# A change to a kernel

A Trainium2 kernel in raw Bass. Each change is traced through the code before it is run; then its result is given, and at the end why.

## The inputs

From the reference program:

~~~python
kernel_name = 'mk_cond_seq_d2_seqx_r4_63f1ce'
~~~

The reference program's inputs, by name, type and shape:

~~~text
x: float32 [64, 64, 256]
cond_256: float32 [64, 64]
L0_cond_attn_gamma_w: float32 [256, 64]
L0_cond_attn_beta_w: float32 [256, 64]
L0_cond_W_q: float32 [256, 256]
L0_cond_W_k: float32 [256, 256]
L0_cond_W_v: float32 [256, 256]
L0_cond_W_o: float32 [256, 256]
L0_cond_attn_alpha_w: float32 [256, 64]
L0_cond_ffn_gamma_w: float32 [256, 64]
L0_cond_ffn_beta_w: float32 [256, 64]
L0_cond_gate_w: float32 [1024, 256]
L0_cond_hidden_w: float32 [1024, 256]
L0_cond_out_w: float32 [256, 1024]
L0_cond_out_b: float32 [256]
L0_cond_ffn_alpha_w: float32 [256, 64]
L1_cond_weight: float32 [256]
L1_cond_bias: float32 [256]
L1_cond_lin_w: float32 [256, 64]
L1_cond_lin_b: float32 [256]
~~~

## The kernel

This version passes the check below. Parts that the changes do not touch are left out, as marked.

~~~python
from contextlib import ExitStack
import numpy as np
import concourse.bass as bass
from concourse import mybir
F32, F32R, BF16, I32 = mybir.dt.float32, mybir.dt.float32r, mybir.dt.bfloat16, mybir.dt.int32
ALU, ACT, AX = mybir.AluOpType, mybir.ActivationFunctionType, mybir.AxisListType
P = 128
B, L, D = 64, 64, 256
HEADS, DH = 16, 16
DT = 64
HID = 4 * D
KD = D // P
SEQ = 8
TOK = SEQ * L
GROUPS = B // SEQ
TT = TOK // P
G = 2
J = 4
CH = HID // P
# ... lines 20 to 33 stand in the diff
    c[p, C_ID + p] = 1
    c[p, C_PAR + (p // DH) % 2] = 1
    c[p, C_NEG + p % J] = -1
    for e in range(2):
# ... lines 38 to 50 stand in the diff
        def sem(name):
# ... lines 52 to 57 stand in the diff
        wo = sb("wo", [P, 2, KD, D], F32R)
        gh = sb("gh", [P, 2, KD, 2 * HID], F32R)
        wout = sb("wout", [P, 2, CH, D], F32R)
        outb = sb("outb", [P, KD])
        tabs = sb("tabs", [P, len(TABLES), KD, B])
        w2 = sb("w2", [P, D])
# ... lines 64 to 77 left out
        work_b = sb("work_b", [P, KD, TOK])
        work_c = sb("work_c", [P, 2, TOK])
        work_d = sb("work_d", [P, KD, TOK])
        os_ = sb("os", [P, 2, G, TOK], F32R)
        x2 = sb("x2", [P, KD, TOK])
        x2s = sb("x2s", [P, 2, KD, TOK], F32R)
        act_t = sb("act_t", [P, 2, TOK])
        hs = sb("hs", [P, 2, 2, TOK], F32R)
        final = sb("final", [P, TT, D])
        shift = sb("shift", [P, TT, D])
# ... lines 88 to 94 stand in the diff
        ident = cst[:, C_ID:C_ID + P]
        setup_area = pt[0:DT].rearrange("p b j q -> p (b j q)")
        n_tab = len(TABLES) * D
        tabw = setup_area[:, 0:n_tab].rearrange("p (t n) -> p t n", n=D)
        linw = setup_area[:, n_tab:n_tab + D]
        cond = setup_area[:, n_tab + D:n_tab + D + B]
        lnw_b, lnb_b, linb_b = final[:, 0, :], final[:, 1, :], final[:, 2, :]
# ... lines 102 to 114 stand in the diff
                  "rb_mm", "gate_mm", "hidden_mm", "out_mm", "ft_mm"))
        k_ready, q_ready, v_ready, max_ready, negmax_ready, p_ready = map(
            sem, ("k_ready", "q_ready", "v_ready", "max_ready", "negmax_ready", "p_ready"))
        norm1_steps, xs_scaled, xn_gamma, xn_beta, xs_hi, xs_lo = map(
            sem, ("norm1_steps", "xs_scaled", "xn_gamma", "xn_beta", "xs_hi", "xs_lo"))
        o_steps, o_hi, o_lo, x2_steps, sq_ready, x2_gamma = map(
            sem, ("o_steps", "o_hi", "o_lo", "x2_steps", "sq_ready", "x2_gamma"))
# ... lines 122 to 135 stand in the diff
                cols = slice(HID * h, HID * h + HID)
                chunks.append((ktiles(ghT)[:, k, cols], gh[:, 0, k, cols], gh[:, 1, k, cols]))
        for h in range(2):
            cs = slice(CH // 2 * h, CH // 2 * h + CH // 2)
            chunks.append((ktiles(outT)[:, cs], wout[:, 0, cs], wout[:, 1, cs]))
        def stage_view(n):
            flat = stage[n % 2][:, :, :].rearrange("p a n -> p (a n)")
# ... lines 143 to 150 stand in the diff
            if m is not None:
                return tabs[:, t, m, bass.ds(g * SEQ, SEQ)].unsqueeze(2).to_broadcast([P, SEQ, L])
# ... lines 153 to 173 stand in the diff
                    sp.wait_ge(xt_mm, g)
                sp.dma_start(xtok[:, :, :], x_v[g]).then_inc(ld_x, 16)
            def load_res(g):
                if later(g):
                    sp.wait_ge(x2_steps, 2 * g)
# ... lines 179 to 185 stand in the diff
            def move_pairs(g):
                sp.wait_ge(k_ready, 3 * g + 1)
                for j in range(J):
                    r = slice(32 * j, 32 * j + 32)
                    sp.dma_start(kpair[r, :, j, :], kTb[r, :, :]).then_inc(kpair_moved, 16)
                sp.wait_ge(q_ready, 3 * g + 1)
                for j in range(J):
# ... lines 193 to 221 stand in the diff
                load_x(i + 1)
                load_res(i)
                if first:
# ... lines 225 to 231 left out
                step(i)
            load_res(GROUPS - 1)
            store(GROUPS - 3)
# ... lines 235 to 253 stand in the diff
                    pe.wait_ge(p_ready, 4 * g)
                for k in range(KD):
                    for t in range(TT):
                        last = nc.tensor.transpose(banks[:, 4 + k, P * t:P * t + P],
                                                   xtok[:, t, P * k:P * k + P], ident)
                last.then_inc(xt_mm, 1)
            def project_qk(g, which, done):
                for m in range(G):
                    c = D * which + P * m
                    for n, (k, a, b) in enumerate(passes):
                        if b and m == 0:
                            pe.wait_ge(xs_lo, g + 1)
                        last = mm(banks[:, 4 + m, :], wqk[:, a, k, c:c + P], xs[:, b, k, :],
# ... lines 267 to 271 left out
            def q_proj(g):
                pe.wait_ge(k_ready, 3 * g + 3)
                project_qk(g, 0, q_mm)
# ... lines 275 to 280 stand in the diff
                            wcols = wv[:, k, :].rearrange("p (j e d) -> p j e d", e=2, d=DH)[:, :, e, :]
                            last = mm(banks[64 * e:64 * e + 64, 6 + b // 4, P * (b % 4):P * (b % 4) + P],
                                      xn[:, k, L * b:L * b + L], wcols, start=(k == 0), stop=(k == KD - 1))
                last.then_inc(v_mm, 1)
            def scores_for_max(g, n):
# ... lines 286 to 291 left out
                h, base = n // 2, 6 - 2 * (n % 2)
# ... lines 293 to 328 left out
            def o_proj(g):
                pe.wait_ge(o_hi, 2 * g + 2)
                pe.wait_ge(o_lo, 2 * g + 2)
                for m in range(KD):
                    for n, (k, a, b) in enumerate(passes):
                        last = mm(banks[:, 6 + m, :], wo[:, a, k, P * m:P * m + P], os_[:, b, k, :],
                                  start=(n == 0), stop=(n == 5))
                last.then_inc(op_mm, 1)
            def square_sums(g):
# ... lines 338 to 367 stand in the diff
                pe.wait_ge(h_hi, CH * f + c + 1)
                pe.wait_ge(h_lo, CH * f + c + 1)
                for m in range(KD):
                    for a, b in ((0, 0), (1, 0), (0, 1)):
                        last = mm(banks[:, m, :], wout[:, a, c, P * m:P * m + P], hs[:, c % 2, b, :],
# ... lines 373 to 394 stand in the diff
                if fed:
                    gate_hidden(f, 0)
# ... lines 397 to 426 left out
                if fed:
                    gate_hidden(f, 6)
                if more:
# ... lines 430 to 463 stand in the diff
            def cut_hi(n):
                act.wait_ge(ld_stage[n % 2], 16 * (n // 2 + 1))
                nc.scalar.activation(chunks[n][1], stage_view(n), ACT.Copy).then_inc(stage_hi, 1)
            def xs_split(g):
                act.wait_ge(xn_beta, g + 1)
                nc.scalar.activation(xs[:, 0], xn[:, :, :], ACT.Copy).then_inc(xs_hi, 1)
            def k_out(g):
                act.wait_ge(k_mm, g + 1)
                nc.scalar.activation(kTb[:, :, :], banks[:, 4:6, :], ACT.Copy).then_inc(k_ready, 1)
                for e in range(2):
                    nc.scalar.activation(kpar[:, :, :, e, :], by_seq(banks[:, 4:6, :]), ACT.Copy,
                                         scale=cst[:, C_PAR + e:C_PAR + e + 1]).then_inc(k_ready, 1)
            def v_out(g):
                act.wait_ge(v_mm, g + 1)
# ... lines 478 to 490 stand in the diff
                if c >= 2 or later(f):
                    act.wait_ge(out_mm, CH * f + c - 1)
                nc.scalar.activation(hs[:, c % 2, 0, :], act_t[:, c % 2, :], ACT.Copy).then_inc(h_hi, 1)
            def exp(g, n):
# ... lines 495 to 497 left out
                nc.scalar.activation(pt[:, b:b + 4].rearrange("p b j q -> p (b j q)"),
                                     banks[:, 4:6, :].rearrange("p k n -> p (k n)"), ACT.Exp,
                                     scale=SCALE).then_inc(p_ready, 1)
            def o_split(g, h):
                act.wait_ge(o_steps, 4 * g + 2 * h + 2)
                nc.scalar.activation(os_[:, 0, h, :], work_c[:, 1, :], ACT.Copy).then_inc(o_hi, 1)
            def square(g):
                act.wait_ge(x2_steps, 2 * g + 2)
# ... lines 506 to 513 stand in the diff
                    act.wait_ge(out_stored, 16 * f)
                nc.scalar.activation(final[:, :, :].rearrange("p t n -> p (t n)"),
                                     banks[:, 2:4, :].rearrange("p k n -> p (k n)"), ACT.Copy)\
                    .then_inc(x3_tok, 1)
# ... lines 518 to 576 stand in the diff
                head(i + 1)
            main(GROUPS - 1, more=False)
            copy_x3(GROUPS - 2)
# ... lines 580 to 590 stand in the diff
            def rsqrt(steps, n, v, y, t):
# ... lines 592 to 609 stand in the diff
                dve.wait_ge(tables_mm, 1)
# ... lines 611 to 616 stand in the diff
                V.tensor_tensor(cvec[0:B], cvec[0:B], lnb_b[0:B], ALU.add).then_inc(setup_dve, 1)
                dve.wait_ge(setup_dve, 3)
                V.tensor_tensor(cvec[0:B], cvec[0:B], lnw_b[0:B], ALU.mult).then_inc(setup_dve, 1)
# ... lines 620 to 629 stand in the diff
                    V.bn_stats(stat[:, 0, t, :], xtok[:, t, :]).then_inc(norm1_steps, 1)
                dve.wait_ge(norm1_steps, N1 * g + TT)
                V.memset(nt1[:, 2, :], 0.0)
                for t in range(TT):
                    V.bn_aggr(mv[:, 0, t, :], stat[:, 0, t, :]).then_inc(norm1_steps, 1)
# ... lines 635 to 664 left out
            def normalise(g, h):
                dve.wait_ge(den_mm, 2 * g + h + 1)
                V.reciprocal(work_c[:, 0, :], banks[:, 7, :]).then_inc(o_steps, 1)
                dve.wait_ge(o_steps, 4 * g + 2 * h + 1)
                dve.wait_ge(o_mm, 2 * g + h + 1)
                if h:
                    dve.wait_ge(o_hi, 2 * g + 1)
                    dve.wait_ge(o_lo, 2 * g + 1)
                V.tensor_tensor(work_c[:, 1, :], banks[:, 6, :], work_c[:, 0, :], ALU.mult).then_inc(o_steps, 1)
            def residual1(g):
                dve.wait_ge(op_mm, g + 1)
                dve.wait_ge(ld_res, 16 * g + 16)
                V.tensor_tensor(by_seq(work_b[:, :, :]), by_seq(banks[:, 6:8, :]), table(AA, g), ALU.mult)\
                    .then_inc(x2_steps, 1)
                dve.wait_ge(x2_steps, 2 * g + 1)
                V.tensor_tensor(x2[:, :, :], work_b[:, :, :], xres[:, :, :], ALU.add).then_inc(x2_steps, 1)
# ... lines 681 to 717 stand in the diff
                    V.bn_stats(stat[:, 1, t, :], final[:, t, :]).then_inc(ln_steps, 1)
                dve.wait_ge(ln_steps, LN * f + TT)
# ... lines 720 to 735 stand in the diff
            def main(g, fed=True, more=True, ln=True):
                f = g - 1
# ... lines 738 to 743 stand in the diff
                fill(1)
                max_over_keys(g, 2)
# ... lines 746 to 777 stand in the diff
                main(i)
# ... lines 779 to 791 stand in the diff
            def scale_x(g):
                pool.wait_ge(norm1_steps, N1 * g + N1)
                tt(xtok[:, :, :], xtok[:, :, :], nt1[:, 1, :].unsqueeze(2).to_broadcast([P, TT, D]),
                   ALU.mult).then_inc(xs_scaled, 1)
# ... lines 796 to 798 left out
            def xs_split(g):
                pool.wait_ge(xs_hi, g + 1)
                tt(xs[:, 1], xn[:, :, :], xs[:, 0].bitcast(F32), ALU.subtract).then_inc(xs_lo, 1)
            def o_split(g, h):
                pool.wait_ge(o_hi, 2 * g + h + 1)
                tt(os_[:, 1, h, :], work_c[:, 1, :], os_[:, 0, h, :].bitcast(F32), ALU.subtract).then_inc(o_lo, 1)
            def x2_by_gamma(g):
# ... lines 806 to 878 stand in the diff
        condT=np.asarray(cond_256).T,
        tabT=np.stack([layer0(t + "_w").T for t in TABLES], axis=1),
        linT=np.asarray(L1_cond_lin_w).T,
# ... lines 882 to 885 left out
        wvT=layer0("W_v").T,
        woT=layer0("W_o").T,
# ... lines 888 to 895 stand in the diff
    args = [nc.dram_tensor(k, a.shape, mybir.dt.from_np(a.dtype), kind="ExternalInput").ap()
            for k, a in arrays.items()]
# ... lines 898 to 901 left out
~~~

## The check

Each version is built for the chip and then run in the instruction-level simulator with its race detector on. The run must end, and the outputs must be finite and agree with the reference within bounds. A version can fail by a data race, a semaphore race, a deadlock, NaN or inf, wrong values, a read of memory that it has not written, or a refusal by the build. The simulator fills memory that was never written with NaN and refuses most reads of bytes that still belong to an earlier tile.

## Change 1, to the kernel above

~~~diff
--- before.py
+++ after.py
@@ -20,14 +20,15 @@
 SCALE = (HEADS / D) ** 0.5
 EPS_RMS, EPS_LN = 1e-6, 1e-5
 NEWTON = 3
-LD_CONST = 16 * 9
+LD_TABLE = 16 * 3
+LD_SHIFT = 16 * 5
 SETUP_TANH, SETUP_SHIFT = 1, 5
 ZEROED = 3
 RSQRT_MAGIC = float(0x5F3759DF)
 TABLES = ("attn_gamma", "attn_beta", "attn_alpha", "ffn_gamma", "ffn_beta", "ffn_alpha")
 GA, BA, AA, GF, BF, AF = range(6)
-C_ID, C_PAR, C_NEG, C_BLK, C_ONE, C_ROW = 0, 128, 130, 134, 166, 198
-C_END = C_ROW + TT * P
+C_ID, C_PAR, C_NEG, C_BLK, C_ONE, C_ROW, C_SEL = 0, 128, 130, 134, 166, 198, 202
+C_END = C_SEL + G * SEQ * 2
 def shape_constants():
     c = np.zeros((P, C_END), np.float32)
     p = np.arange(P)
@@ -38,13 +39,12 @@
         c[64 * e:64 * e + 64, C_BLK + DH * e:C_BLK + DH * e + DH] = 1
     c[:, C_ONE:C_ONE + 32] = 1
     for t in range(TT):
-        c[32 * t, C_ROW + P * t:C_ROW + P * t + P] = 1
-    sel = np.zeros((P, G * SEQ, 2, 64), np.float32)
+        c[32 * t, C_ROW + t] = 1
     for r in range(P):
-        sel[r, (r % 64) // J, r // 64, :] = 1
-    return c, sel.reshape(P, G * SEQ * P)
+        c[r, C_SEL + 2 * ((r % 64) // J) + r // 64] = 1
+    return c
 def build(nc, x, xT, condT, tabT, linT, linb, lnw, lnb, wqkT, wvT, woT, ghT, outT, outb_dram,
-          consts, sel_dram, out):
+          consts, out):
     with ExitStack() as ctx:
         def sb(name, shape, dt=F32):
             return ctx.enter_context(nc.sbuf_tensor(name, shape, dt))
@@ -52,6 +52,7 @@
             return ctx.enter_context(nc.semaphore(name))
         cst = sb("cst", [P, C_END])
         sel = sb("sel", [P, G * SEQ, P], BF16)
+        row = sb("row", [P, TT, P])
         identb = sb("identb", [P, 64], BF16)
         wqk = sb("wqk", [P, 2, KD, 2 * D], F32R)
         wv = sb("wv", [P, KD, D])
@@ -88,7 +89,7 @@
         stat = sb("stat", [P, 2, TT, 6])
         mv = sb("mv", [P, 2, TT, 2])
         nt1 = sb("nt1", [P, 3, TT])
-        nt3 = sb("nt3", [P, 4, TT])
+        nt3 = sb("nt3", [P, 3, TT])
         nt2 = sb("nt2", [P, 3, P])
         banks = ctx.enter_context(nc.psum_tensor("banks", [P, 8, 512], F32))
         shift_dram = nc.dram_tensor("shift_dram", [B, D], F32, kind="Internal").ap()
@@ -102,13 +103,14 @@
         cvec = final[:, 3, :]
         v_psum = banks[:, 6:8, :].rearrange("p k (b j d) -> p (k b) j d", b=4, d=DH)
         max_t = banks[:, 6, :].bitcast(BF16)[:, 0:L]
-        ld_const, ld_x, ld_res, ld_shift = map(sem, ("ld_const", "ld_x", "ld_res", "ld_shift"))
+        ld_tables, ld_wv, ld_lin, ld_x, ld_res, ld_shift = map(
+            sem, ("ld_tables", "ld_wv", "ld_lin", "ld_x", "ld_res", "ld_shift"))
         ld_stage = (sem("ld_stage0"), sem("ld_stage1"))
         kpair_moved, qpair_moved, out_stored, shift_stored = map(
             sem, ("kpair_moved", "qpair_moved", "out_stored", "shift_stored"))
-        zeroed = sem("zeroed")
-        tables_mm, tables_ready, identb_ready, setup_dve, setup_act = map(
-            sem, ("tables_mm", "tables_ready", "identb_ready", "setup_dve", "setup_act"))
+        zeroed, selectors_ready = sem("zeroed"), sem("selectors_ready")
+        tables_mm, shift_mm, tables_ready, identb_ready, setup_dve, setup_act = map(
+            sem, ("tables_mm", "shift_mm", "tables_ready", "identb_ready", "setup_dve", "setup_act"))
         stage_hi, stage_lo = sem("stage_hi"), sem("stage_lo")
         k_mm, q_mm, v_mm, s_mm, mt_mm, st_mm, den_mm, o_mm, xt_mm, op_mm, ss_mm, rb_mm, gate_mm, hidden_mm, out_mm, ft_mm = map(
             sem, ("k_mm", "q_mm", "v_mm", "s_mm", "mt_mm", "st_mm", "den_mm", "o_mm", "xt_mm", "op_mm", "ss_mm",
@@ -122,14 +124,12 @@
         norm2_steps, x2n_steps, x2s_hi, x2s_lo = map(
             sem, ("norm2_steps", "x2n_steps", "x2s_hi", "x2s_lo"))
         tanh_ready, h_steps, h_hi, h_lo = map(sem, ("tanh_ready", "h_steps", "h_hi", "h_lo"))
-        x2_kept, x3_steps, x3_tok, ln_steps, ln_scaled, final_steps = map(
-            sem, ("x2_kept", "x3_steps", "x3_tok", "ln_steps", "ln_scaled", "final_steps"))
+        x2_kept, x3_steps, x3_tok, ln_steps, final_steps = map(
+            sem, ("x2_kept", "x3_steps", "x3_tok", "ln_steps", "final_steps"))
         stage = (work_b, work_d)
         def ktiles(a):
             return a.rearrange("(k p) n -> p k n", p=P)
         chunks = [(ktiles(wqkT), wqk[:, 0], wqk[:, 1]), (ktiles(woT), wo[:, 0], wo[:, 1])]
-        sel_v = sel_dram.rearrange("p (h c m) -> h p c m", h=2, c=SEQ)
-        chunks += [(sel_v[h], sel[:, SEQ * h:SEQ * h + SEQ], None) for h in range(2)]
         EARLY = len(chunks)
         for k in range(KD):
             for h in range(2):
@@ -143,8 +143,8 @@
             shape = chunks[n][1].shape
             flat = flat[:, 0:int(np.prod(shape[1:]))]
             return flat if len(shape) == 2 else flat.rearrange("p (a n) -> p a n", a=shape[1])
-        def n_lo(n):
-            return sum(c[2] is not None for c in chunks[:n])
+        def cut_in_slot(c):
+            return range(EARLY + 2 * (c - 3), EARLY + 2 * (c - 2)) if 3 <= c <= 5 else ()
         def later(g):
             return not isinstance(g, int) or g > 0
         def table(t, g, m=None):
@@ -153,21 +153,23 @@
             return tabs[:, t, :, bass.ds(g * SEQ, SEQ)].unsqueeze(3).to_broadcast([P, KD, SEQ, L])
         def by_seq(ap):
             return ap.rearrange("p k (b t) -> p k b t", b=SEQ)
+        def by_token(ap):
+            return ap.rearrange("p (b t) -> p b t", b=SEQ)
         x_v = x.rearrange("(g c b) t f -> g (b t) c f", g=GROUPS, c=TT)
         out_v = out.rearrange("(g c b) t f -> g (b t) c f", g=GROUPS, c=TT)
         xT_v = xT.rearrange("(k p) (g n) -> g p k n", p=P, g=GROUPS)
         shift_v = shift_dram.rearrange("(g c b) f -> g b c f", g=GROUPS, c=TT)
         passes = [(k, a, b) for a, b in ((0, 0), (1, 0), (0, 1)) for k in range(KD)]
-        RS = 2 + 3 * NEWTON
-        N1, N2, LN = 2 * TT + 2 + RS, 1 + RS, 2 * TT + 2 + RS
+        RS = 1 + 3 * NEWTON
+        N1, N2, LN = 2 * TT + 2 + RS, 1 + RS, 2 * TT + 1 + RS
+        X3, FS = 2 * KD, 2 * TT
         block = ctx.enter_context(nc.Block())
         @block.sync
         def _(sp):
             def load_stage(n):
                 if n >= 2:
                     sp.wait_ge(stage_hi, n - 1)
-                    if n_lo(n - 1):
-                        sp.wait_ge(stage_lo, n_lo(n - 1))
+                    sp.wait_ge(stage_lo, n - 1)
                 sp.dma_start(stage_view(n), chunks[n][0]).then_inc(ld_stage[n % 2], 16)
             def load_x(g):
                 if later(g):
@@ -179,7 +181,7 @@
                 sp.dma_start(xres[:, :, :], xT_v[g]).then_inc(ld_res, 16)
             def load_shift(f):
                 if later(f):
-                    sp.wait_ge(final_steps, 2 * f)
+                    sp.wait_ge(final_steps, FS * f)
                 for b in range(2):
                     sp.dma_start(shift[64 * b:64 * b + 64, :, :],
                                  shift_v[f][b:b + 1].to_broadcast([L, TT, D])).then_inc(ld_shift, 16)
@@ -193,29 +195,30 @@
                     r = slice(32 * j, 32 * j + 32)
                     sp.dma_start(qpair[r, :, j, :], qT[r, :, :]).then_inc(qpair_moved, 16)
             def store(f):
-                sp.wait_ge(final_steps, 2 * f + 2)
+                sp.wait_ge(final_steps, FS * f + FS)
                 sp.dma_start(out_v[f], final[:, :, :]).then_inc(out_stored, 16)
             load_x(0)
-            sp.dma_start(cst[:, :], consts).then_inc(ld_const, 16)
-            sp.dma_start(cond, condT).then_inc(ld_const, 16)
-            sp.dma_start(tabw, tabT).then_inc(ld_const, 16)
-            sp.dma_start(linw, linT).then_inc(ld_const, 16)
-            for n in range(2):
-                load_stage(n)
+            sp.dma_start(tabw, tabT).then_inc(ld_tables, 16)
+            sp.dma_start(cond, condT).then_inc(ld_tables, 16)
+            sp.dma_start(cst[:, :], consts).then_inc(ld_tables, 16)
+            load_stage(0)
+            sp.dma_start(wv[:, :, :], ktiles(wvT)).then_inc(ld_wv, 16)
+            sp.dma_start(linw, linT).then_inc(ld_lin, 16)
             for dst, src in ((lnw_b, lnw), (lnb_b, lnb), (linb_b, linb)):
-                sp.dma_start(dst, src.to_broadcast([P, D])).then_inc(ld_const, 16)
-            sp.dma_start(outb[:, :], outb_dram).then_inc(ld_const, 16)
-            sp.dma_start(wv[:, :, :], ktiles(wvT)).then_inc(ld_const, 16)
-            for n in range(2, EARLY):
+                sp.dma_start(dst, src.to_broadcast([P, D])).then_inc(ld_lin, 16)
+            sp.dma_start(outb[:, :], outb_dram).then_inc(ld_lin, 16)
+            for n in range(1, EARLY + 2):
                 load_stage(n)
             sp.wait_ge(setup_dve, SETUP_SHIFT)
             sp.dma_start(shift_dram, cvec[0:B]).then_inc(shift_stored, 16)
             sp.wait_ge(zeroed, ZEROED)
             move_pairs(0)
+            load_stage(EARLY + 2)
+            load_stage(EARLY + 3)
+            load_x(1)
             load_res(0)
-            load_x(1)
             sp.wait_ge(shift_stored, 16)
-            for n in range(EARLY, len(chunks)):
+            for n in range(EARLY + 4, len(chunks)):
                 load_stage(n)
             move_pairs(1)
             def step(i, first=False):
@@ -235,19 +238,25 @@
             load_shift(GROUPS - 2)
             store(GROUPS - 2)
             load_shift(GROUPS - 1)
-            store(GROUPS - 1)
-            sp.wait_ge(out_stored, 16 * GROUPS)
+            for h in range(2):
+                tiles = slice(TT // 2 * h, TT // 2 * h + TT // 2)
+                sp.wait_ge(final_steps, FS * (GROUPS - 1) + TT + TT // 2 * (h + 1))
+                sp.dma_start(out_v[GROUPS - 1][:, tiles], final[:, tiles, :]).then_inc(out_stored, 16)
+            sp.wait_ge(out_stored, 16 * (GROUPS + 1))
         @block.tensor
         def _(pe):
             mm = nc.tensor.matmul
-            def setup():
-                pe.wait_ge(ld_const, LD_CONST)
+            def setup_tables():
+                pe.wait_ge(ld_tables, LD_TABLE)
                 for t in range(len(TABLES)):
                     for k in range(KD):
                         c = (t * KD + k) * B
-                        mm(banks[:, c // 512, c % 512:c % 512 + B], tabw[:, t, P * k:P * k + P], cond,
-                           start=True, stop=True)
-                mm(banks[0:B, 2, 0:D], cond, linw, start=True, stop=True).then_inc(tables_mm, 1)
+                        last = mm(banks[:, c // 512, c % 512:c % 512 + B], tabw[:, t, P * k:P * k + P], cond,
+                                  start=True, stop=True)
+                last.then_inc(tables_mm, 1)
+            def setup_shift():
+                pe.wait_ge(ld_lin, LD_SHIFT)
+                mm(banks[0:B, 2, 0:D], cond, linw, start=True, stop=True).then_inc(shift_mm, 1)
             def transpose_x(g):
                 pe.wait_ge(xs_scaled, g + 1)
                 if later(g):
@@ -275,6 +284,7 @@
             def v_proj(g):
                 if later(g):
                     pe.wait_ge(x2_steps, 2 * g)
+                    pe.wait_ge(norm2_steps, N2 * (g - 1) + 1)
                 for b in range(SEQ):
                     for k in range(KD):
                         for e in range(2):
@@ -338,30 +348,34 @@
                 pe.wait_ge(sq_ready, g + 1)
                 for t in range(TT):
                     for k in range(KD):
-                        last = mm(banks[32 * t:32 * t + 32, 0, 0:P], cst[:, C_ONE:C_ONE + 32],
+                        last = mm(banks[32 * t:32 * t + 32, 7, 0:P], cst[:, C_ONE:C_ONE + 32],
                                   work_c[:, k, P * t:P * t + P], start=(k == 0), stop=(k == KD - 1))
                 last.then_inc(ss_mm, 1)
             def spread_rms(g):
                 pe.wait_ge(norm2_steps, N2 * g + N2)
+                if later(g):
+                    pe.wait_ge(x3_steps, X3 * g - KD)
                 for t in range(TT):
-                    last = mm(banks[:, 1, P * t:P * t + P], cst[:, C_ROW + P * t:C_ROW + P * t + P],
-                              nt2[:, 1, :], start=True, stop=True)
+                    last = mm(banks[:, 1, P * t:P * t + P], row[:, t, :], nt2[:, 1, :], start=True, stop=True)
                 last.then_inc(rb_mm, 1)
-            def gate_hidden(f, c):
+            def gate_hidden(f, c, alternate=False):
+                base, back = (2 + 2 * (c % 2), 2) if alternate else (2, 1)
                 if c == 0:
-                    pe.wait_ge(x2s_hi, f + 1)
+                    pe.wait_ge(x2s_hi, KD * f + 1)
                     if later(f):
                         pe.wait_ge(x3_tok, f)
-                else:
-                    pe.wait_ge(h_steps, 2 * CH * f + 2 * c - 1)
+                elif c >= back:
+                    pe.wait_ge(h_steps, 2 * CH * f + 2 * (c - back) + 1)
                 for part, done in enumerate((gate_mm, hidden_mm)):
-                    if c and part:
-                        pe.wait_ge(h_steps, 2 * CH * f + 2 * c)
+                    if c >= back and part:
+                        pe.wait_ge(h_steps, 2 * CH * f + 2 * (c - back) + 2)
                     w = HID * part + P * c
                     for n, (k, a, b) in enumerate(passes):
-                        if c == 0 and part == 0 and n == 4:
-                            pe.wait_ge(x2s_lo, f + 1)
-                        last = mm(banks[:, 2 + part, :], gh[:, a, k, w:w + P], x2s[:, b, k, :],
+                        if c == 0 and part == 0 and n == 1:
+                            pe.wait_ge(x2s_hi, KD * f + KD)
+                        if c == 0 and part == 0 and n >= 4:
+                            pe.wait_ge(x2s_lo, KD * f + k + 1)
+                        last = mm(banks[:, base + part, :], gh[:, a, k, w:w + P], x2s[:, b, k, :],
                                   start=(n == 0), stop=(n == 5))
                     last.then_inc(done, 1)
             def ffn_out(f, c):
@@ -373,22 +387,24 @@
                                   start=(c == 0 and a == b == 0), stop=(c == CH - 1 and b == 1))
                 last.then_inc(out_mm, 1)
             def transpose_out(f):
-                pe.wait_ge(x3_steps, 3 * f + 3)
-                for t in range(TT):
-                    for k in range(KD):
+                for k in range(KD):
+                    pe.wait_ge(x3_steps, X3 * f + KD + k + 1)
+                    for t in range(TT):
                         c = 256 * (t % 2) + P * k
                         last = nc.tensor.transpose(banks[:, 2 + t // 2, c:c + P],
                                                    work_d[:, k, P * t:P * t + P], ident)
                 last.then_inc(ft_mm, 1)
             def head(g, norm2=True, ln=True):
+                if norm2:
+                    square_sums(g - 1)
                 k_proj(g)
                 if ln:
-                    transpose_out(g - 2)
-                if norm2:
-                    square_sums(g - 1)
+                    ffn_out(g - 2, CH - 1)
                 v_proj(g)
                 if norm2:
                     spread_rms(g - 1)
+                if ln:
+                    transpose_out(g - 2)
                 q_proj(g)
             def main(g, fed=True, more=True):
                 f = g - 1
@@ -430,34 +446,40 @@
                     transpose_x(g + 1)
                 if fed:
                     ffn_out(f, 5)
+                o_proj(g)
+                if fed:
                     gate_hidden(f, 7)
-                o_proj(g)
-                if fed:
                     ffn_out(f, 6)
-                    ffn_out(f, 7)
-            setup()
+            setup_tables()
             transpose_x(0)
-            pe.wait_ge(stage_lo, n_lo(EARLY))
-            pe.wait_ge(stage_hi, EARLY)
+            setup_shift()
+            pe.wait_ge(ld_wv, 16)
+            pe.wait_ge(stage_lo, 1)
+            pe.wait_ge(stage_hi, 1)
             head(0, norm2=False, ln=False)
+            pe.wait_ge(selectors_ready, 2)
+            pe.wait_ge(identb_ready, 2)
             main(0, fed=False)
             head(1, ln=False)
             pe.wait_ge(stage_hi, len(chunks))
-            pe.wait_ge(stage_lo, n_lo(len(chunks)))
+            pe.wait_ge(stage_lo, len(chunks))
             main(1)
             head(2)
             with pe.Fori(2, GROUPS - 1) as i:
                 main(i)
                 head(i + 1)
             main(GROUPS - 1, more=False)
+            square_sums(GROUPS - 1)
+            ffn_out(GROUPS - 2, CH - 1)
+            spread_rms(GROUPS - 1)
             transpose_out(GROUPS - 2)
-            square_sums(GROUPS - 1)
-            spread_rms(GROUPS - 1)
-            gate_hidden(GROUPS - 1, 0)
-            for c in range(1, CH):
-                gate_hidden(GROUPS - 1, c)
-                ffn_out(GROUPS - 1, c - 1)
-            ffn_out(GROUPS - 1, CH - 1)
+            for c in range(2):
+                gate_hidden(GROUPS - 1, c, alternate=True)
+            for c in range(2, CH):
+                gate_hidden(GROUPS - 1, c, alternate=True)
+                ffn_out(GROUPS - 1, c - 2)
+            for c in range(CH - 2, CH):
+                ffn_out(GROUPS - 1, c)
             transpose_out(GROUPS - 1)
         @block.scalar
         def _(act):
@@ -478,13 +500,13 @@
                 for e in range(2):
                     r = slice(64 * e, 64 * e + 64)
                     nc.scalar.activation(vblk[r, :, :, e, :], v_psum[r], ACT.Copy).then_inc(v_ready, 1)
-            def tanh(f, c):
+            def tanh(f, c, base=2):
                 act.wait_ge(gate_mm, CH * f + c + 1)
                 if c == 0 and later(f):
-                    act.wait_ge(x3_steps, 3 * f)
+                    act.wait_ge(x3_steps, X3 * f)
                 if c >= 2 or later(f):
                     act.wait_ge(h_lo, CH * f + c - 1)
-                nc.scalar.activation(act_t[:, c % 2, :], banks[:, 2, :], ACT.Tanh, scale=0.5)\
+                nc.scalar.activation(act_t[:, c % 2, :], banks[:, base, :], ACT.Tanh, scale=0.5)\
                     .then_inc(tanh_ready, 1)
             def hidden_hi(f, c):
                 act.wait_ge(h_steps, 2 * CH * f + 2 * c + 2)
@@ -506,8 +528,9 @@
                 act.wait_ge(o_lo, 2 * g + 2)
                 nc.scalar.activation(work_c[:, :, :], x2[:, :, :], ACT.Square).then_inc(sq_ready, 1)
             def x2_split(g):
-                act.wait_ge(x2n_steps, 2 * g + 2)
-                nc.scalar.activation(x2s[:, 0], work_b[:, :, :], ACT.Copy).then_inc(x2s_hi, 1)
+                for k in range(KD):
+                    act.wait_ge(x2n_steps, 2 * KD * g + KD + k + 1)
+                    nc.scalar.activation(x2s[:, 0, k], work_b[:, k, :], ACT.Copy).then_inc(x2s_hi, 1)
             def copy_x3(f):
                 act.wait_ge(ft_mm, f + 1)
                 if later(f):
@@ -518,59 +541,54 @@
             def keep_x2(f):
                 act.wait_ge(ft_mm, f)
                 nc.scalar.activation(work_d[:, :, :], x2[:, :, :], ACT.Copy).then_inc(x2_kept, 1)
-            def ln_scale(f):
-                act.wait_ge(ln_steps, LN * f + LN)
-                for t in range(TT):
-                    nc.scalar.activation(final[:, t, :], final[:, t, :], ACT.Identity, scale=nt3[:, 1, t:t + 1],
-                                         bias=nt3[:, 3, t:t + 1]).then_inc(ln_scaled, 1)
-            def feed(f, c):
-                tanh(f, c)
+            def feed(f, c, base=2):
+                tanh(f, c, base)
                 hidden_hi(f, c)
             def head(g, norm2=True, ln=True):
                 k_out(g)
+                v_out(g)
                 if ln:
                     copy_x3(g - 2)
-                v_out(g)
                 if norm2:
                     x2_split(g - 1)
                     keep_x2(g - 1)
-            def main(g, fed=True, more=True, ln=True):
+            def main(g, fed=True, more=True):
                 f = g - 1
                 def fill(c):
                     if fed:
                         feed(f, c)
+                    else:
+                        for n in cut_in_slot(c):
+                            cut_hi(n)
                 for c in range(4):
                     fill(c)
-                if ln:
-                    ln_scale(g - 2)
                 exp(g, 0)
                 fill(4)
                 exp(g, 1)
                 exp(g, 2)
+                o_split(g, 0)
                 fill(5)
-                o_split(g, 0)
                 exp(g, 3)
+                o_split(g, 1)
                 fill(6)
-                o_split(g, 1)
-                fill(7)
                 if more:
                     xs_split(g + 1)
+                if fed:
+                    tanh(f, 7)
                 square(g)
-            for n in range(2):
-                cut_hi(n)
+                if fed:
+                    hidden_hi(f, 7)
+            cut_hi(0)
+            xs_split(0)
+            cut_hi(1)
             act.wait_ge(setup_dve, SETUP_TANH)
             nc.scalar.activation(cvec[0:B], cvec[0:B], ACT.Tanh).then_inc(setup_act, 1)
-            for n in range(2, EARLY):
-                cut_hi(n)
-            xs_split(0)
             act.wait_ge(zeroed, ZEROED)
             head(0, norm2=False, ln=False)
-            for n in range(EARLY, len(chunks)):
-                cut_hi(n)
-            main(0, fed=False, ln=False)
+            main(0, fed=False)
             head(1, ln=False)
             act.wait_ge(shift_stored, 16)
-            main(1, ln=False)
+            main(1)
             head(2)
             with act.Fori(2, GROUPS - 1) as i:
                 main(i)
@@ -580,11 +598,8 @@
             x2_split(GROUPS - 1)
             keep_x2(GROUPS - 1)
             for c in range(CH):
-                feed(GROUPS - 1, c)
-                if c == 2:
-                    ln_scale(GROUPS - 2)
+                feed(GROUPS - 1, c, 2 + 2 * (c % 2))
             copy_x3(GROUPS - 1)
-            ln_scale(GROUPS - 1)
         @block.vector
         def _(dve):
             V = nc.vector
@@ -592,18 +607,17 @@
                 V.tensor_scalar(y.bitcast(I32), v.bitcast(I32), -0.5, RSQRT_MAGIC, ALU.mult, ALU.add)\
                     .then_inc(steps, 1)
                 dve.wait_ge(steps, n + 1)
-                V.tensor_scalar(v, v, -0.5, None, ALU.mult).then_inc(steps, 1)
-                dve.wait_ge(steps, n + 2)
                 for r in range(NEWTON):
                     V.tensor_tensor(t, y, y, ALU.mult).then_inc(steps, 1)
+                    dve.wait_ge(steps, n + 3 * r + 2)
+                    V.scalar_tensor_tensor(out=t, in0=t, scalar=-0.5, in1=v, op0=ALU.mult, op1=ALU.mult)\
+                        .then_inc(steps, 1)
                     dve.wait_ge(steps, n + 3 * r + 3)
-                    V.tensor_tensor(t, t, v, ALU.mult).then_inc(steps, 1)
-                    dve.wait_ge(steps, n + 3 * r + 4)
                     V.scalar_tensor_tensor(out=y, in0=t, scalar=1.5, in1=y, op0=ALU.add, op1=ALU.mult)\
                         .then_inc(steps, 1)
-                    dve.wait_ge(steps, n + 3 * r + 5)
-            def setup():
-                dve.wait_ge(ld_const, LD_CONST)
+                    dve.wait_ge(steps, n + 3 * r + 4)
+            def setup_tables():
+                dve.wait_ge(ld_tables, LD_TABLE)
                 for e in range(2):
                     V.tensor_copy(identb[64 * e:64 * e + 64, :], ident[64 * e:64 * e + 64, 64 * e:64 * e + 64])\
                         .then_inc(identb_ready, 1)
@@ -611,6 +625,9 @@
                 n = len(TABLES) * KD * B
                 V.tensor_copy(tabs[:, :, :, :].rearrange("p t k b -> p (t k b)"),
                               banks[:, 0:2, :].rearrange("p k n -> p (k n)")[:, 0:n]).then_inc(tables_ready, 1)
+            def setup_shift():
+                dve.wait_ge(ld_lin, LD_SHIFT)
+                dve.wait_ge(shift_mm, 1)
                 V.tensor_tensor(cvec[0:B], banks[0:B, 2, 0:D], linb_b[0:B], ALU.add).then_inc(setup_dve, 1)
                 V.tensor_tensor(w2[:, :], lnw_b, lnw_b, ALU.mult).then_inc(setup_dve, 1)
                 dve.wait_ge(setup_act, 1)
@@ -620,10 +637,9 @@
                 dve.wait_ge(setup_dve, 4)
                 V.tensor_tensor(cvec[0:B], cvec[0:B], lnb_b[0:B], ALU.add).then_inc(setup_dve, 1)
             def cut_lo(n):
-                if chunks[n][2] is not None:
-                    dve.wait_ge(stage_hi, n + 1)
-                    V.tensor_tensor(chunks[n][2], stage_view(n), chunks[n][1].bitcast(F32), ALU.subtract)\
-                        .then_inc(stage_lo, 1)
+                dve.wait_ge(stage_hi, n + 1)
+                V.tensor_tensor(chunks[n][2], stage_view(n), chunks[n][1].bitcast(F32), ALU.subtract)\
+                    .then_inc(stage_lo, 1)
             def norm1(g):
                 dve.wait_ge(ld_x, 16 * g + 16)
                 for t in range(TT):
@@ -681,37 +697,39 @@
             def norm2(g):
                 v, y, t = (nt2[:, i, :] for i in range(3))
                 dve.wait_ge(ss_mm, g + 1)
-                V.tensor_scalar(v, banks[:, 0, 0:P], 1.0 / D, EPS_RMS, ALU.mult, ALU.add).then_inc(norm2_steps, 1)
+                V.tensor_scalar(v, banks[:, 7, 0:P], 1.0 / D, EPS_RMS, ALU.mult, ALU.add).then_inc(norm2_steps, 1)
                 dve.wait_ge(norm2_steps, N2 * g + 1)
                 rsqrt(norm2_steps, N2 * g + 1, v, y, t)
             def scale_x2(g):
                 dve.wait_ge(x2_gamma, g + 1)
                 dve.wait_ge(rb_mm, g + 1)
-                V.tensor_tensor(work_b[:, :, :], work_b[:, :, :],
-                                banks[:, 1, :].unsqueeze(1).to_broadcast([P, KD, TOK]), ALU.mult)\
-                    .then_inc(x2n_steps, 1)
-                dve.wait_ge(x2n_steps, 2 * g + 1)
-                V.tensor_tensor(by_seq(work_b[:, :, :]), by_seq(work_b[:, :, :]), table(BF, g), ALU.add)\
-                    .then_inc(x2n_steps, 1)
-            def feed(f, c):
+                for k in range(KD):
+                    V.tensor_tensor(work_b[:, k, :], work_b[:, k, :], banks[:, 1, :], ALU.mult)\
+                        .then_inc(x2n_steps, 1)
+                for k in range(KD):
+                    dve.wait_ge(x2n_steps, 2 * KD * g + k + 1)
+                    V.tensor_tensor(by_token(work_b[:, k, :]), by_token(work_b[:, k, :]), table(BF, g, k), ALU.add)\
+                        .then_inc(x2n_steps, 1)
+            def feed(f, c, base=2):
                 a = act_t[:, c % 2, :]
                 dve.wait_ge(tanh_ready, CH * f + c + 1)
-                V.scalar_tensor_tensor(out=a, in0=a, scalar=1.0, in1=banks[:, 2, :], op0=ALU.add,
+                V.scalar_tensor_tensor(out=a, in0=a, scalar=1.0, in1=banks[:, base, :], op0=ALU.add,
                                        op1=ALU.mult).then_inc(h_steps, 1)
                 dve.wait_ge(h_steps, 2 * CH * f + 2 * c + 1)
                 dve.wait_ge(hidden_mm, CH * f + c + 1)
-                V.scalar_tensor_tensor(out=a, in0=a, scalar=0.5, in1=banks[:, 3, :], op0=ALU.mult,
+                V.scalar_tensor_tensor(out=a, in0=a, scalar=0.5, in1=banks[:, base + 1, :], op0=ALU.mult,
                                        op1=ALU.mult).then_inc(h_steps, 1)
             def residual2(f):
                 dve.wait_ge(out_mm, CH * f + CH)
+                dve.wait_ge(h_lo, CH * f + CH)
                 for m in range(KD):
                     V.scalar_tensor_tensor(
-                        out=act_t[:, m, :].rearrange("p (b t) -> p b t", b=SEQ),
-                        in0=banks[:, m, :].rearrange("p (b t) -> p b t", b=SEQ), scalar=outb[:, m:m + 1],
+                        out=by_token(act_t[:, m, :]), in0=by_token(banks[:, m, :]), scalar=outb[:, m:m + 1],
                         in1=table(AF, f, m), op0=ALU.add, op1=ALU.mult).then_inc(x3_steps, 1)
-                dve.wait_ge(x3_steps, 3 * f + 2)
                 dve.wait_ge(x2_kept, f + 1)
-                V.tensor_tensor(work_d[:, :, :], work_d[:, :, :], act_t[:, :, :], ALU.add).then_inc(x3_steps, 1)
+                for m in range(KD):
+                    dve.wait_ge(x3_steps, X3 * f + m + 1)
+                    V.tensor_tensor(work_d[:, m, :], work_d[:, m, :], act_t[:, m, :], ALU.add).then_inc(x3_steps, 1)
             def layernorm(f):
                 dve.wait_ge(x3_tok, f + 1)
                 for t in range(TT):
@@ -720,16 +738,25 @@
                 V.memset(nt3[:, 2, :], 0.0)
                 for t in range(TT):
                     V.bn_aggr(mv[:, 1, t, :], stat[:, 1, t, :]).then_inc(ln_steps, 1)
-                v, y, t, nb = (nt3[:, i, :] for i in range(4))
+                v, y, t = (nt3[:, i, :] for i in range(3))
                 dve.wait_ge(ln_steps, LN * f + 2 * TT)
                 V.tensor_scalar(v, mv[:, 1, :, 1], EPS_LN, None, ALU.add).then_inc(ln_steps, 1)
                 dve.wait_ge(ln_steps, LN * f + 2 * TT + 1)
                 rsqrt(ln_steps, LN * f + 2 * TT + 1, v, y, t)
-                V.scalar_tensor_tensor(out=nb, in0=mv[:, 1, :, 0], scalar=-1.0, in1=y, op0=ALU.mult,
-                                       op1=ALU.mult).then_inc(ln_steps, 1)
-            def head(g, norm2_=True):
+            def finish(f):
+                for t in range(TT):
+                    V.scalar_tensor_tensor(out=final[:, t, :], in0=final[:, t, :], scalar=mv[:, 1, t, 0:1],
+                                           in1=w2[:, :], op0=ALU.subtract, op1=ALU.mult).then_inc(final_steps, 1)
+                dve.wait_ge(ld_shift, 32 * f + 32)
+                for t in range(TT):
+                    dve.wait_ge(final_steps, FS * f + t + 1)
+                    V.scalar_tensor_tensor(out=final[:, t, :], in0=final[:, t, :], scalar=nt3[:, 1, t:t + 1],
+                                           in1=shift[:, t, :], op0=ALU.mult, op1=ALU.add).then_inc(final_steps, 1)
+            def head(g, norm2_=True, ln=True):
                 if norm2_:
                     norm2(g - 1)
+                if ln:
+                    residual2(g - 2)
                 if norm2_:
                     scale_x2(g - 1)
                 q_out(g)
@@ -738,6 +765,9 @@
                 def fill(c):
                     if fed:
                         feed(f, c)
+                    else:
+                        for n in cut_in_slot(c):
+                            cut_lo(n)
                 fill(0)
                 max_over_keys(g, 0)
                 max_over_keys(g, 1)
@@ -746,32 +776,32 @@
                 max_over_keys(g, 3)
                 fill(2)
                 negate_max(g)
+                fill(3)
+                fill(4)
                 if ln:
                     layernorm(g - 2)
+                normalise(g, 0)
+                if ln:
+                    finish(g - 2)
+                fill(5)
                 if more:
                     norm1(g + 1)
-                fill(3)
-                fill(4)
-                normalise(g, 0)
-                fill(5)
+                normalise(g, 1)
                 fill(6)
-                normalise(g, 1)
                 if more:
                     scale_xn(g + 1)
+                residual1(g)
                 fill(7)
-                residual1(g)
-                if fed:
-                    residual2(f)
             norm1(0)
-            setup()
-            for n in range(EARLY):
-                cut_lo(n)
+            setup_tables()
+            cut_lo(0)
+            dve.wait_ge(tables_ready, 1)
             scale_xn(0)
-            head(0, norm2_=False)
-            for n in range(EARLY, len(chunks)):
-                cut_lo(n)
+            cut_lo(1)
+            setup_shift()
+            head(0, norm2_=False, ln=False)
             main(0, fed=False, ln=False)
-            head(1)
+            head(1, ln=False)
             main(1, ln=False)
             head(2)
             with dve.Fori(2, GROUPS - 1) as i:
@@ -779,13 +809,17 @@
                 head(i + 1)
             main(GROUPS - 1, more=False)
             norm2(GROUPS - 1)
+            residual2(GROUPS - 2)
             scale_x2(GROUPS - 1)
             for c in range(CH):
-                feed(GROUPS - 1, c)
+                feed(GROUPS - 1, c, 2 + 2 * (c % 2))
                 if c == 1:
                     layernorm(GROUPS - 2)
+                if c == 3:
+                    finish(GROUPS - 2)
             residual2(GROUPS - 1)
             layernorm(GROUPS - 1)
+            finish(GROUPS - 1)
         @block.gpsimd
         def _(pool):
             tt = nc.gpsimd.tensor_tensor
@@ -806,73 +840,60 @@
                 pool.wait_ge(x2_steps, 2 * g + 2)
                 tt(by_seq(work_b[:, :, :]), by_seq(x2[:, :, :]), table(GF, g), ALU.mult).then_inc(x2_gamma, 1)
             def x2_split(g):
-                pool.wait_ge(x2s_hi, g + 1)
-                tt(x2s[:, 1], work_b[:, :, :], x2s[:, 0].bitcast(F32), ALU.subtract).then_inc(x2s_lo, 1)
+                for k in range(KD):
+                    pool.wait_ge(x2s_hi, KD * g + k + 1)
+                    tt(x2s[:, 1, k], work_b[:, k, :], x2s[:, 0, k].bitcast(F32), ALU.subtract).then_inc(x2s_lo, 1)
             def hidden_lo(f, c):
                 pool.wait_ge(h_hi, CH * f + c + 1)
                 tt(hs[:, c % 2, 1, :], act_t[:, c % 2, :], hs[:, c % 2, 0, :].bitcast(F32), ALU.subtract)\
                     .then_inc(h_lo, 1)
-            def finish(f):
-                pool.wait_ge(ln_scaled, TT * f + TT)
-                pool.wait_ge(ld_shift, 32 * f + 32)
-                tt(final[:, :, :], final[:, :, :], w2[:, :].unsqueeze(1).to_broadcast([P, TT, D]), ALU.mult)\
-                    .then_inc(final_steps, 1)
-                pool.wait_ge(final_steps, 2 * f + 1)
-                tt(final[:, :, :], final[:, :, :], shift[:, :, :], ALU.add).then_inc(final_steps, 1)
-            def head(g):
-                x2_split(g - 1)
-            def main(g, fed=True, more=True, ln=True):
+            def main(g, fed=True, more=True):
                 f = g - 1
                 def fill(c):
                     if fed:
                         hidden_lo(f, c)
-                fill(0)
-                fill(1)
-                fill(2)
+                for c in range(5):
+                    fill(c)
+                o_split(g, 0)
+                fill(5)
                 if more:
                     scale_x(g + 1)
-                fill(3)
-                if ln:
-                    finish(g - 2)
-                fill(4)
-                fill(5)
-                o_split(g, 0)
+                o_split(g, 1)
                 fill(6)
-                o_split(g, 1)
                 if more:
                     shift_xn(g + 1)
-                fill(7)
-                if more:
                     xs_split(g + 1)
                 x2_by_gamma(g)
+                fill(7)
             nc.gpsimd.memset(vblk[:, :, :, :, :], 0.0).then_inc(zeroed, 1)
             nc.gpsimd.memset(kpair[:, :, :, :], 0.0).then_inc(zeroed, 1)
+            scale_x(0)
             nc.gpsimd.memset(qpair[:, :, :, :], 0.0).then_inc(zeroed, 1)
-            scale_x(0)
             pool.wait_ge(tables_ready, 1)
             shift_xn(0)
             xs_split(0)
-            main(0, fed=False, ln=False)
-            head(1)
-            main(1, ln=False)
-            head(2)
+            nc.gpsimd.tensor_copy(sel[:, :, :].rearrange("p c (e k) -> p (c e) k", e=2),
+                                  cst[:, C_SEL:C_SEL + 2 * G * SEQ].unsqueeze(2).to_broadcast([P, 2 * G * SEQ, L]))\
+                .then_inc(selectors_ready, 1)
+            nc.gpsimd.tensor_copy(row[:, :, :], cst[:, C_ROW:C_ROW + TT].unsqueeze(2).to_broadcast([P, TT, P]))\
+                .then_inc(selectors_ready, 1)
+            main(0, fed=False)
+            x2_split(0)
+            main(1)
+            x2_split(1)
             with pool.Fori(2, GROUPS - 1) as i:
                 main(i)
-                head(i + 1)
+                x2_split(i)
             main(GROUPS - 1, more=False)
             x2_split(GROUPS - 1)
             for c in range(CH):
                 hidden_lo(GROUPS - 1, c)
-                if c == 3:
-                    finish(GROUPS - 2)
-            finish(GROUPS - 1)
 def kernel(x, cond_256, L1_cond_weight, L1_cond_bias, L1_cond_lin_w, L1_cond_lin_b, **w):
     import concourse.bacc as bacc
     from concourse.bass_utils import run_bass_kernel_spmd
     def layer0(name):
         return np.asarray(w["L0_cond_" + name])
     x = np.asarray(x)
-    consts, sel = shape_constants()
     arrays = dict(
         x=x,
         xT=x.reshape(B * L, D).T,
@@ -888,8 +909,7 @@
         ghT=np.concatenate([layer0("gate_w").T, layer0("hidden_w").T], axis=1),
         outT=layer0("out_w").T,
         outb=layer0("out_b").reshape(KD, P).T,
-        consts=consts,
-        sel=sel,
+        consts=shape_constants(),
     )
     arrays = {k + "_in": np.ascontiguousarray(a) for k, a in arrays.items()}
     nc = bacc.Bacc("TRN2", target_bir_lowering=False, num_devices=1)
~~~

### Trace

**Step 1. Inventory, in diff order.**
- Constants: `LD_TABLE`=48, `LD_SHIFT`=80, `C_ROW` narrowed to 4 columns, `C_SEL` added, `sel_dram` gone.
- Buffers: `row` added, `nt3` has 3 rows.
- Semaphores: `ld_tables`, `ld_wv`, `ld_lin`, `shift_mm`, `selectors_ready` added; `ld_const`, `ln_scaled` gone.
- Chunks: 8 in all, `EARLY`=2, cut in slots 3 to 5 of `main(0)`. RS=10, N2=11, LN=19, X3=4, FS=8.
- SP: load order, and last store in two halves.
- PE: setup split, `square_sums` on bank 7, `spread_rms` and `v_proj` waits, `gate_hidden` alternate banks 4/5, `ffn_out(...,7)` moved into the head, `o_proj` earlier.
- ACT: per-k `x2_split`, `ln_scale` removed, order changed.
- DVE: new `rsqrt`, `residual2` moved to the head, new `finish`.
- Pool: `finish` removed, `sel` and `row` built on chip.

**Step 2. Selectors.** Old `sel[r, (r%64)//J, r//64, :]`. New column is `2*((r%64)//J) + r//64`, expanded by `"p c (e k) -> p (c e) k"`: 16·2=32 by 64. They match. `row[32t, t, :]`=1 reproduces the old matrix. Pool reads `cst` after `tables_ready`, which DVE raises after `ld_tables`≥48. PE waits `selectors_ready`≥2 before `main(0)`; `row` is first read in `head(1)`. Pool's operands lie in SBUF. Space: `row` +2048 B, `cst` −476·4=−1904, `nt3` −16, net +128 B.

**Step 3. Load counts.** `ld_tables` has three DMAs, total 48. `ld_lin` has linw, three vectors and outb: 80. A DMA semaphore shared by several transfers in flight together proves landing only at their full total, as the Trainium skill says; both waits ask for the total. `wv` has its own wait of 16.

**Step 4. Does startup deadlock?** Pool `scale_x(0)` follows `norm1(0)`, PE `transpose_x(0)` follows it, and DVE `cut_lo(0)` needs ACT `cut_hi(0)`, which needs only stage 0. ACT `xs_split(0)` waits for `xn_beta` from Pool, fed by DVE `scale_xn(0)`. Then come `cut_hi(1)`, `cut_lo(1)`, `setup_shift`. SP `load_stage(3)` waits for hi and lo at 2, both reached. `setup_dve` reaches 1, ACT does Tanh, then 5 is reached. SP stores the shift and moves the pairs.

**Step 5. Chunks 2 to 7.** `cut_in_slot`: 3→{2,3}, 4→{4,5}, 5→{6,7}. `load_stage(4)` needs hi/lo 3. DVE reaches `cut_lo(2)` after `negate_max(0)`, which needs `move_pairs(0)`, issued earlier. `load_stage(5)` needs 4. `load_stage(6)` needs 5, given in slot 4, and `load_x(1)` ahead of it needs only `xt_mm`≥1. ACT slot 5 follows `o_split(0,0)`, fed by DVE `normalise(0,0)`, before DVE slot 5. No cycle there. Does `residual1(0)` overwrite `work_b` under chunk 6? It comes after `cut_lo(6)` on DVE, which waited for `stage_hi`, and between the two DVE waits in `normalise(0, 1)` for `o_steps` of its own later reciprocal, which covers the read in `cut_lo(6)`. `wo` is chunk 1: cut on ACT before `o_hi`, on DVE before `o_steps`, and `o_proj` waits for both chains.

**Step 6. rsqrt.** First step n+1, then r gives n+3r+2, +3, +4; the last is n+10=RS. `t = (y² · -0.5)·v`, `y=(t+1.5)y`: the same arithmetic, each same-engine result waited for. norm2: 1+10=11. layernorm: 4+4+1+10=19.

**Step 7. Bank 7 for square sums.** `square_sums(g-1)` waits for `sq_ready`, hence for `residual1(g-1)` that read banks 6 and 7. DVE then reads bank 7 in `norm2`; PE meanwhile writes banks 4/5 in `k_proj`. `v_proj` overwrites 6/7 only after `norm2_steps`≥11(g-1)+1, the first norm2 step. Head(1): ≥1. Collision closed.

**Step 8. Banks 0 and 1.** `ffn_out(g-2,7)` finishes in the head; `residual2(g-2)` reads; `spread_rms(g-1)` waits for `X3*(g-1)-KD`. For head(2): 4−2=2, the two reads of residual2(0). For head(5): 14=4·3+2. Tail: 26=4·6+2. The next `ffn_out(f,0)` follows `x2s_hi`, after `scale_x2` read bank 1.

**Step 9. Head cycle?** PE: squares, k, ffn 7, v, spread, transpose_out, q. DVE: norm2, residual2, scale_x2, q_out. residual2 needs `x2_kept`≥g-1, raised in the previous head, and `h_lo`≥8(g-1). ffn 7 needs `hidden_hi(7)`, which needs DVE fill(7), all at the end of main. ACT `copy_x3` follows `v_out`, and PE issues v before the transposes. `keep_x2(g-1)` overwrites `work_d` only at `ft_mm`≥g-1. This runs through.

**Step 10. Per-k x2 split.** Steps per g: two multiplies, two adds. ACT waits 4g+3, 4g+4. PE: n=0 needs hi 2f+1, n=1 hi 2f+2, n=4 lo 2f+1, n=5 lo 2f+2; `passes[4]` has k=0, `passes[5]` k=1. Correct.

**Step 11. End of main.** PE: ffn 5, `o_proj(g)`, gate 7, ffn 6. DVE: normalise 1, fill 6, scale_xn, residual1, fill 7. ACT: o_split 1, fill 6, xs_split, tanh 7, square, hidden_hi 7. Tanh 7 needs gate 7, which needs `o_hi` already given and feed 6. Square needs residual1, ahead of fill 7 on DVE. Pool's `x2_by_gamma` then fill 7 agrees. The middle of PE's main is left out; gate c waits for feed c-1 still, and DVE's fill 3, fill 4, normalise 0, fill 5 order is kept.

**Step 12. `act_t`.** `residual2` writes both slots after `h_lo`≥8f+8; `tanh(f,0)` waits for `x3_steps`≥4f. Splitting the old single add in two moves the second count from 3f to 4f.

**Step 13. finish.** (x−mean)·w2, then ·y + shift, equal to the old formula. The second pass waits 8f+t+1. `load_shift(f)` waits 8f, `store` 8f+8. `ln_scaled` went with both its users. `step`'s body is partly omitted; the visible tail `load_res`, `store(5)`, `load_shift(6)` agrees with finish(5) in main(7). `copy_x3(f)` still has `out_stored`≥16f.

**Step 14. Tail.** Base 2+2·(c%2) is used by PE, ACT and DVE alike. Chunk 1 on banks 4/5 has no h wait: is exp(7,3) finished? `x2s_hi` for g=7 comes later on ACT, and gate 0 waits for it. Gate 2 waits for h 1 then 2; gate 3 for 3 then 4: exactly the readers of its banks. `hidden_hi(c)` waits for ffn c-2. Halved stores: 56+4+2=62 and 64; total 16·9=144. Both closed.

**Step 15. Setup data overwritten?** `final` holds lnw and cvec; `copy_x3(0)` is after ACT's wait on `shift_stored`. `pt` holds linw and cond; `exp(0,0)` depends on scores issued after `setup_shift` on PE. The shift result in bank 2 is read in DVE `setup_shift`, before `q_out(0)`; gate use comes in main(1).

**Step 16. Weighing.** No fault was followed to a failure. The riskiest new access is the bank 7 square sum read by DVE while PE nears `v_proj`; `pe.wait_ge(norm2_steps, N2 * (g - 1) + 1)` closes it. The residual risk lies in the omitted parts of PE's main and SP's step. The version is expected to pass.

Verdict before the run: it passes the check (chance of passing: 85 in 100).

### Result

The version passed the check.

## Why change 1 passed

A near version failed with a data race:

~~~text
RaceCondition: Single-core race (core 0)
READ(tabs) without proper synchronization with prior op WRITE(tabs) which is DVE instruction #24, but this READ is only synchronized with DVE instructions through #21.
Prior Instruction I-2519 : DVE TensorCopy wait:S[tables_mm]>=1 out=[dt.float32@tabs_set:[[768, 128], [1, 768]]] in=[dt.float32@banks_set:[[4096, 128], [1, 768]]]  update:S[tables_ready]++1
Current Instruction I-2523 : DVE TensorTensor wait:S[xt_mm]>=1 out=[dt.float32@xn_set:[[1024, 128], [1, 1024]]] in=[dt.float32@banks_set+2048:[[4096, 128], [1, 1024]], dt.float32@tabs_set:[[768, 128], [64, 2], [1, 8], [0, 64]]] op=AluOpType.mult  update:S[xn_gamma]++1
~~~

From that version to this one:

~~~diff
--- before.py
+++ after.py
@@ -796,4 +796,5 @@
             setup_tables()
             cut_lo(0)
+            dve.wait_ge(tables_ready, 1)
             scale_xn(0)
             cut_lo(1)
~~~

The easiest place to break was the split of the DVE `setup`. `setup_tables` writes `tabs` with a `tensor_copy` that increments `tables_ready`, and `scale_xn(0)` soon reads `tabs` on the same engine. In the passing kernel the shift arithmetic stood between them. Its `dve.wait_ge(setup_dve, 3)` and `dve.wait_ge(setup_dve, 4)` waited on DVE instructions issued after that copy, and so ordered it too. The change moves those waits into `setup_shift()`, which now runs after `scale_xn(0)`.

The near version had no replacement. Its message names the pair: TensorCopy I-2519, DVE instruction #24, writes `tabs`, and TensorTensor I-2523 reads it carrying only `wait:S[xt_mm]>=1`. That wait reaches DVE through `norm1(0)`, which fits "only synchronized with DVE instructions through #21". `cut_lo(0)` lies between the two but waits on `stage_hi`, which says nothing about the copy. The added `dve.wait_ge(tables_ready, 1)` names the copy's own increment.

The rule comes from the message: program order on DVE does not order a write before a read. The Trainium skill's Vector engine page agrees that the DRAIN does not make a same-engine read-after-write safe, though it measured that one intervening DVE op removes the stale read. The near version on a chip: not run.

The trace in hindsight. The forecast was right. Step 7 through step 14 closed the PSUM and counter risks soundly: 14 = 4·3+2, 26 = 4·6+2, and 62, 64 and 144 all recount. The hazard that the near version shows was missed, however. Step 2 credits `tables_ready` to Pool alone, and step 4 passes from `cut_lo(0)` to `scale_xn(0)` without quoting `dve.wait_ge(tables_ready, 1)` or listing the `setup_dve` waits that moved away. Steps 11 and 13 leaned partly on left-out lines of PE's main and SP's step; the pass settles those doubts for the simulator.

To carry over. When a setup routine is split or reordered on one DVE queue, list the waits that leave the path between each write and its later read on that engine, and find there a wait that reaches the writer's own increment or a later DVE instruction's, directly or through another engine, or an explicit drain.
